# A change to a kernel

A Trainium2 kernel in Tile. Each change is traced through the code before it is run; then its result is given, and at the end why.

## The kernel

This version passes the check below. Parts that the changes do not touch are left out, as marked.

~~~python
import math
from contextlib import ExitStack
import concourse.bass as bass
import concourse.tile as tile
from concourse import mybir
from concourse.bass import ds
from concourse.masks import make_identity
from concourse._compat import with_exitstack
F32 = mybir.dt.float32
BF16 = mybir.dt.bfloat16
I32 = mybir.dt.int32
AF = mybir.ActivationFunctionType
ALU = mybir.AluOpType
AX = mybir.AxisListType
P = 128
CH = 16
ROUND = 16
RING = 64
BINS = 64
NBLK = 512
GT = 4
GL = 2
FAR = float(1 << 21)
NEG = -1e30
HUGE = 3e38
MINIT = -1e25
# ... lines 27 to 32 stand in the diff
RANK = dict(table=0, empty=0, gather=1, attend=1, prepare=2, mask=3, typed=3, late=4, query=1)
PLAN_US = None
GATHER_US = 1.31
HOP_US = 0.12
class When:
    def __init__(self):
        self.us = None
class Lock:
    def __init__(self):
        self.free, self.queue = 0.0, []
    def take(self):
        w = When()
        if self.free is None:
            self.queue.append(w)
        else:
            w.us, self.free = self.free, None
        return w
    def give(self, us):
        if self.queue:
            self.queue.pop(0).us = us
        else:
            self.free = us
class Work:
    def __init__(self, cols, rows=1.0):
        self.cols, self.rows = 4 * cols, rows
class Clock:
    SPAN, RISE, HOLD = 3.413, 0.78, 0.42
    def __init__(self):
        self.window, self.busy, self.full = 0, 0.0, False
    def run(self, us, work):
        window, busy, full = self.window, self.busy, self.full
        left = work.cols * work.rows
        while True:
            w = int(us / self.SPAN)
            if w != window:
                full = w == window + 1 and busy >= (self.HOLD if full else self.RISE) * self.SPAN
                window, busy = w, 0.0
            rate = 2400.0 if full else 1200.0
            took = min(left / rate, (w + 1) * self.SPAN - us + 1e-6)
            us, busy, left = us + took, busy + took, left - took * rate
            if left <= 1e-3:
                break
        late = 0.2 + (1.0 - work.rows) * work.cols / rate
        return us, us + late, (window, busy, full)
class Plan:
    def __init__(self, us=0.0):
        self.free = {e: us for e in ("PE", "DVE", "ACT", "POOL", "SP", "DMA")}
        self.threads, self.born = [], 0
        self.clock = Clock()
    def spawn(self, steps, rank, us=0.0):
        self.born += 1
        t = [rank, self.born, us, steps, None]
        self.threads.append(t)
        self.step(t, None)
# ... lines 87 to 91 left out
    def start(self, t):
        engines, took, needs = t[4]
        us = t[2]
        for x in needs:
            at = x.us if isinstance(x, When) else x
# ... lines 97 to 105 left out
    def run(self):
        while self.threads:
            best = None
            for t in self.threads:
                at = self.start(t)
                if at is not None:
                    key = (at[1], -1 if at[2] == "POOL" and t[0] != RANK["gather"] else t[0], t[1])
                    if best is None or key < best[0]:
                        best = (key, t, at)
            assert best is not None, "the plan is stuck"
            _, t, (end, us, e) = best
            if e == "PE":
                self.free[e], end, state = self.clock.run(us, t[4][1])
                self.clock.window, self.clock.busy, self.clock.full = state
            else:
                self.free[e] = end
            end += HOP_US
            self.step(t, (end, e) if isinstance(t[4][0], tuple) else end)
def dve_us(n):
    return 0.15 + n / 960
def act_us(n):
    return 0.14 + n / 1200
def slot_profile(n, e, tiles):
    lam = e / n
    p, below, tail = math.exp(-lam), 0.0, []
    for s in range(int(4 * lam) + 64):
        below += p
        tail.append(n * (1.0 - below))
        p *= lam / (s + 1)
    out = []
    for t in range(tiles):
        allowed = max(0.02, t * P - 2.0 * math.sqrt(t * P))
        out.append(max(4, next(s for s, x in enumerate(tail) if x <= allowed)))
    return out
@with_exitstack
def gnn_kernel(ctx: ExitStack, tc: tile.TileContext, x, src, dst, etype, ntype, Wk, Wq, Wv, Wa,
               Watt, Wmsg, pri, skip, ln_g, ln_b, ff_w, ff_b, out):
    nc = tc.nc
    N, D = x.shape
    E = src.shape[0]
    L, NT = Wk.shape[:2]
    H, RT, HS = Watt.shape[1:4]
    NTILE = -(-N // P)
    NP = NTILE * P
    KB = NBLK // P
    BL = -(-E // NBLK)
    EC = KB * BL
    EP = P * EC
    ELAST = E - (P - 1) * EC
    assert D == P and H * HS == P and 0 < ELAST <= EC and NTILE < BINS and GT * P == 512
# ... lines 156 to 161 stand in the diff
    SLOTS = sum(profile)
    assert max(profile) + 1 <= RING
    NODST = BINS * P - 1
    dram = ctx.enter_context(tc.tile_pool(name="dram", bufs=1, space=bass.MemoryType.DRAM))
    const = ctx.enter_context(tc.tile_pool(name="const", bufs=1))
    def dtile(name, shape, dt=F32):
        return dram.tile(shape, dt, tag=name, name=name)
    tables = [dtile(f"table{i}", [ROWS, ROW]) for i in range(L)]
    qrows = [dtile(f"qrows{i}", [NP, P]) for i in range(L)]
    posd = dtile("posd", [NP], I32)
    hid = dtile("hid", [NP, P])
    xperm = dtile("xperm", [NP, P])
    tyrow = dtile("tyrow", [NP])
    states = [dtile(f"state{i}", [NP, 2 * H + P]) for i in range(L)]
    recs = dtile("recs", [NP, 4], I32)
    over = dtile("over", [NP, 2], I32)
    dsort = dtile("dsort", [NBLK, BL], I32)
    csort = dtile("csort", [NBLK + 1, BL], I32)
    def ctile(name, shape, dt=F32):
        return const.tile(shape, dt, tag=name, name=name)
    ident = ctile("ident", [P, P])
    make_identity(nc, ident)
    eps = ctile("eps", [P, 1])
    nc.vector.memset(eps, EPS)
    init = ctile("init", [P, 2 * H + P])
    nc.vector.memset(init, 0.0)
    nc.vector.memset(init[:, 0:H], MINIT)
# ... lines 189 to 192 left out
    idx_all = ctile("idx_all", [P, SLOTS], I32)
    pen_all = ctile("pen_all", [P, SLOTS], BF16)
# ... lines 195 to 199 left out
    first = early.enter_context(tc.tile_pool(name="first", bufs=1))
    def load_typed(pool, name, w):
        t = pool.tile([P, NT, P], F32, tag=name, name=name)
        nc.sync.dma_start(out=t, in_=w.rearrange("t d o -> d t o"))
        return t
# ... lines 205 to 211 left out
    def load_project(pool, layer):
        wk, wv = load_typed(pool, "wk", Wk[layer]), load_typed(pool, "wv", Wv[layer])
        wq = load_typed(pool, "wq", Wq[layer])
        bk, bv = load_blocks(pool, "bk", Watt[layer]), load_blocks(pool, "bv", Wmsg[layer])
        pr = pool.tile([P, RT], F32, tag="pr", name="pr")
        for h in range(H):
            nc.sync.dma_start(out=pr[h * HS : (h + 1) * HS], in_=pri[layer, h][None, :].to_broadcast([HS, RT]))
        nc.vector.tensor_scalar(pr, pr, float(HS) ** -0.5, None, op0=ALU.mult)
        nc.vector.tensor_tensor(bk, bk, pr[:, :, None].to_broadcast(list(bk.shape)), op=ALU.mult)
        return wk, wv, wq, bk, bv
# ... lines 222 to 225 left out
    pp = prep.enter_context(tc.tile_pool(name="prep", bufs=1, side="right"))
# ... lines 227 to 236 left out
    before = pp.tile([P, 1], I32, tag="before")
# ... lines 238 to 241 left out
    nc.vector.scalar_tensor_tensor(comb, src_i, float(RT), typ_i, op0=ALU.mult, op1=ALU.add)
# ... lines 243 to 259 left out
    with tc.tile_pool(name="prep_ps", bufs=1, space=bass.MemoryType.PSUM) as pps:
# ... lines 261 to 263 left out
        nc.vector.tensor_reduce(bad, tmp, axis=AX.X, op=ALU.add)
# ... lines 265 to 275 left out
    def run(steps):
        try:
            at = steps.send(None)
            while True:
                at = steps.send((0.0, at[0][0]) if isinstance(at[0], tuple) else 0.0)
        except StopIteration as end:
            return end.value
    def load_group(pool, tag, ap, t0, n, bufs):
        t = pool.tile([P, n, P], F32, tag=f"{tag}{n}", name=tag, bufs=bufs)
        nc.sync.dma_start(out=t, in_=ap[t0 * P : (t0 + n) * P].rearrange("(j p) d -> p j d", p=P))
        return t
# ... lines 287 to 289 left out
        us = yield "PE", Work(n * P), needs
# ... lines 291 to 293 left out
    def typed(pool, tag, xT, types, M, cols, rows, opens, ends, clear, needs):
        ready, busy = [When() for _ in range(NT)], [When() for _ in range(NT)]
        masks, last = {}, [0.0]
        def mask():
            for t in range(NT):
                us = yield "DVE", dve_us(M), [*needs, busy[t - XM] if t >= XM else 0.0]
                xm = pool.tile([P, M], F32, tag=f"{tag}{M}", name=tag, bufs=XM)
                nc.vector.scalar_tensor_tensor(xm, types[:, :M], float(t), xT[:, :M], op0=ALU.is_equal, op1=ALU.mult)
                masks[t], ready[t].us, last[0] = xm, us, us
        plan.spawn(mask(), RANK["mask"])
        for t in range(NT):
            busy[t].us = yield "PE", Work(M * (len(cols) + len(rows))), [ready[t], clear]
            xm = masks.pop(t)
            if t == 0:
                for a in opens:
                    nc.tensor.matmul(a, zeros[:, :P], zeros[:, : a.shape[-1]], start=True, stop=False)
            todo = [(w, acc[:, :M], None) for w, acc in cols]
            todo += [(w, acc[:, c : c + P], slice(c, c + P)) for w, acc in rows for c in range(0, M, P)]
            for i, (w, to, c) in enumerate(todo):
                last_of = t == NT - 1 and i in ends
                if c is None:
                    nc.tensor.matmul(to, w[:, t], xm, start=False, stop=last_of)
                else:
                    nc.tensor.matmul(to, xm[:, c], w[:, t], start=False, stop=last_of)
        return busy[-1].us, last[0]
    def copied(pool, tag, acc, M, bufs, needs):
        us, e = yield ("ACT", "DVE"), (act_us(M), dve_us(M)), needs
        t = pool.tile([P, M], F32, tag=f"{tag}{M}", name=tag, bufs=bufs)
        if e == "ACT":
            nc.scalar.copy(t, acc[:, :M])
        else:
            nc.vector.tensor_copy(t, acc[:, :M])
        return t, us
    emptied = []
    def table_rows(banks, st, kT, vT, j, bk, bv, needs, free):
        nodes = slice(j * P, (j + 1) * P)
        width = 2 * HS
        per = TAB // width
        halves = [[], []]
        for t0 in range(0, RT, per):
            i = 2 * t0 // RT
            filled = halves[i]
            for kv, (cT, blk) in enumerate(((kT, bk), (vT, bv))):
                for g in range(P // width):
                    rows = slice(g * width, (g + 1) * width)
                    us = yield "PE", Work(TAB, width / P), [*needs, *emptied[-len(banks):][:1]]
                    tab = banks[len(emptied) % len(banks)]
                    nc.tensor.matmul(tab, cT[rows, nodes], blk[rows, t0 : t0 + per].rearrange("p t o -> p (t o)"),
                                     start=True, stop=True)
                    c0 = kv * P + g * width
                    done = When()
                    emptied.append(done)
                    filled.append(done)
                    def empty(to=st[:, t0 : t0 + per, c0 : c0 + width], tab=tab, done=done, us=us, i=i):
                        done.us, e = yield ("ACT", "DVE"), (act_us(TAB), dve_us(TAB)), [us, free[i]]
                        (nc.scalar.copy if e == "ACT" else nc.vector.tensor_copy)(
                            to, tab.rearrange("p (t o) -> p t o", o=width))
                    plan.spawn(empty(), RANK["empty"])
        return halves
    xperm_rows = lambda g: xperm[g[0] * P : (g[-1] + 1) * P].rearrange("(j p) d -> p j d", p=P)
    pp = keep.enter_context(tc.tile_pool(name="prep2", bufs=1, side="right"))
    qall = kp.tile([P, NTILE, P], F32, tag="qall", name="qall")
    ap = early.enter_context(tc.tile_pool(name="ap", bufs=2))
    ps = early.enter_context(tc.tile_pool(name="ps", bufs=1, space=bass.MemoryType.PSUM))
# ... lines 358 to 363 left out
    def prepare():
# ... lines 365 to 375 left out
        for t0 in range(0, NC1, CB):
# ... lines 377 to 381 left out
            for k in range(KB):
# ... lines 383 to 385 left out
                got = yield "PE", Work(n * 60), [us]
# ... lines 387 to 389 left out
        us = yield "DVE", 1.0, [got]
# ... lines 391 to 397 left out
        for t0 in range(0, NC1, CB):
# ... lines 399 to 401 left out
            for t in range(n):
                nc.gpsimd.indirect_dma_start(
                    out=part[:, t], out_offset=None, in_=dsort,
                    in_offset=bass.IndirectOffsetOnAxis(ap=blk_i[:, t0 + t : t0 + t + 1], axis=0),
                    bounds_check=NBLK - 1, oob_is_err=False)
# ... lines 407 to 413 left out
            if t0:
                yield "DVE", 0.0, [landed]
                yield from wait
            landed, wait = us + 2.5, count()
        yield "DVE", 0.0, [landed]
        yield from wait
        yield "DVE", 0.3, ()
        nc.vector.scalar_tensor_tensor(begin, blk, float(BL), begin, op0=ALU.mult, op1=ALU.add)
# ... lines 422 to 431 left out
        us = yield "DVE", 0.6, ()
# ... lines 433 to 436 left out
        us = yield "DVE", 0.2, ()
        bin_ = pp.tile([P, NTILE], F32, tag="bin_")
        nc.vector.tensor_scalar(bin_, deg, float(BINS - 1), -1.0, op0=ALU.min, op1=ALU.mult)
        got = yield "POOL", 2.0, ()
# ... lines 441 to 452 left out
        us = yield "DVE", 0.3, ()
# ... lines 454 to 458 left out
        for lhs, to in ((ones_b, total), (upper, ahead)):
            for c0 in range(0, BT, 448):
                us = yield "PE", Work(112), [us]
                n_ps = prep_bank()
                nc.tensor.matmul(n_ps[:, :448], lhs, hot_f[:, c0 : c0 + 448], start=True, stop=True)
                us = yield "ACT", act_us(448), [us]
                nc.scalar.copy(to[:, c0 : c0 + 448], n_ps[:, :448])
        yield "DVE", 2 * dve_us(BT), [us]
        upto = sp.tile([P, BT], F32, tag="upto")
        nc.vector.tensor_tensor_scan(upto, total, total, 0.0, op0=ALU.add, op1=ALU.max)
        yield "DVE", dve_us(BT), ()
        nc.vector.tensor_sub(upto, upto, total)
        yield "DVE", dve_us(BT), ()
        nc.vector.tensor_tensor(upto, upto, ahead, op=ALU.add)
        yield "DVE", dve_us(BT), ()
        nc.vector.tensor_tensor(upto, upto, hot_f, op=ALU.mult)
        yield "DVE", dve_us(BT), ()
        pos_f = pp.tile([P, NTILE], F32, tag="pos_f")
        nc.vector.tensor_reduce(pos_f, upto.rearrange("p (b t) -> p t b", b=BINS), axis=AX.X, op=ALU.add)
        us = yield "DVE", 1.0, ()
        pos = pp.tile([P, NTILE], I32, tag="pos")
        nc.vector.tensor_copy(pos, pos_f)
        nc.vector.tensor_copy(mine[:, :, 0], begin[:, :NTILE])
        nc.vector.tensor_copy(mine[:, :, 1], deg)
        nc.vector.tensor_copy(mine[:, :, 2], nid[:, :NTILE])
        nc.vector.tensor_copy(mine[:, :, 3], nt_i)
# ... lines 485 to 491 stand in the diff
            apart(s, "recs")
        got = yield "SP", 0.4, [got + 2.5]
        nc.sync.dma_start(out=posn, in_=posd.rearrange("(t p) -> p t", p=P))
        placed.us = got + 20.0
        us = yield "SP", 0.4, [us + 2.5]
        nc.sync.dma_start(out=rec, in_=recs.rearrange("(t p) c -> p t c", p=P))
        stage.close()
        sq = stage.enter_context(tc.tile_pool(name="slots", bufs=1, side="right"))
        us = yield "DVE", 0.3, [us + 8.0]
        deg_p = sq.tile([P, NTILE], F32, tag="deg_p")
        nc.vector.tensor_copy(deg_p, rec[:, :, 1])
        ty = sq.tile([P, NTILE], F32, tag="ty")
        nc.vector.tensor_copy(ty, rec[:, :, 3])
        yield "DVE", 1.7, ()
        nc.vector.memset(idx_all, 0)
        got = yield "POOL", 0.5, [us]
        slot = sq.tile([P, RING], F32, tag="slot")
        nc.gpsimd.iota(slot, pattern=[[1, RING]], base=0, channel_multiplier=0, allow_small_or_imprecise_dtypes=True)
        for g in WIDE:
            n = len(g)
            xg = sq.tile([P, GT, P], F32, tag="xg", name="xg", bufs=2)
            if g[-1] == NTILE - 1:
# ... lines 514 to 520 stand in the diff
                    bounds_check=N - 1, oob_is_err=False)
            yield "SP", 0.4, [us + 2.5]
            nc.sync.dma_start(out=xperm_rows(g), in_=xg[:, :n])
        empty = sq.tile([P, SLOTS], F32, tag="empty")
        for t in range(NTILE):
            span = slice(offset[t], offset[t] + profile[t])
            us = yield "POOL", GATHER_US, ()
            nc.gpsimd.indirect_dma_start(
                out=idx_all[:, span], out_offset=None, in_=csort,
                in_offset=bass.IndirectOffsetOnAxis(ap=rec[:, t, 0:1], axis=1),
                bounds_check=EP - 1, oob_is_err=False)
            yield "DVE", 0.2, [got]
            nc.vector.tensor_scalar(empty[:, span], slot[:, : profile[t]], deg_p[:, t : t + 1], None, op0=ALU.is_ge)
        yield "DVE", dve_us(SLOTS), ()
        nc.vector.tensor_scalar(pen_all, empty, -HUGE, HUGE, op0=ALU.mult, op1=ALU.add)
        yield "DVE", dve_us(SLOTS), ()
        nc.vector.scalar_tensor_tensor(pen_all, empty, NEG, pen_all, op0=ALU.mult, op1=ALU.add)
        many = sq.tile([P, NTILE], F32, tag="many")
        for t in range(NTILE):
            if t % 8 == 0:
                yield "DVE", 0.5, ()
            nc.vector.memset(many[:, t : t + 1], float(profile[t]))
        us = yield "DVE", 0.8, ()
        nc.vector.tensor_tensor(ov[:, :, 0], rec[:, :, 0], many, op=ALU.add)
# ... lines 545 to 547 left out
        us = yield "PE", Work(P), [us]
# ... lines 549 to 575 left out
        us = yield "DVE", dve_us(NTILE * NT), ()
# ... lines 577 to 600 left out
    wk, wv, wq, bk, bv = w0
    st = first.tile([P, RT, ROW], F32, tag="st", name="st")
# ... lines 603 to 605 left out
    HALF = GL * P
    def bank(pool, name):
        return pool.tile([P, GT * P], F32, tag=name, name=name)
    tabs, kv, xb, aq = [bank(ps, f"tab{i}") for i in range(4)], bank(ps, "kv"), bank(ps, "xb"), bank(ps, "aq")
    def load_nodes(n0, n):
        t = ap.tile([P, GL, P], F32, tag="rows", name="rows", bufs=3)
# ... lines 612 to 616 left out
        if full < n:
            left = N - n0 - full * P
            nc.sync.dma_start(out=t[:left, full], in_=x[n0 + full * P : N])
        return t
    def first_typed():
        read = []
        for i, g in enumerate(GROUPS):
            n0, n = g[0] * P, len(g)
            M = n * P
            got = yield "SP", 0.9, read[-3:][:1] if i > 2 else ()
            rows = load_nodes(n0, n)
# ... lines 628 to 635 left out
    def one_typed(i, rows, ti, got):
        g = GROUPS[i]
        n = len(g)
        M = n * P
        us = yield "DVE", dve_us(M), [got] + ([masked_at[i - 2]] if i > 1 else [])
        tf = ap.tile([P, HALF], F32, tag="types", name="types")
        nc.vector.tensor_copy(tf[:, :M], ti[:, :M])
        xT, us = yield from transposed(xb, rows, n, [got] + ([masked_at[i - 1]] if i else []))
        end, masked_at[i].us = yield from typed(
            ap, "xm", xT, tf, M, [(wk, kv[:, :HALF]), (wv, kv[:, HALF:])], [(wq, aq)],
            [kv, aq[:, :M]], (1, n + 1), queried[i - 1] if i else 0.0, [us])
        if i > 1:
            yield "SP", 0.0, [used[i - 2]]
        kT, ks = yield from copied(ap, "kT", kv[:, :HALF], M, 2, [end])
        vT, vs = yield from copied(ap, "vT", kv[:, HALF:], M, 2, [end])
        columns[i] = kT, vT
        made[i].us = max(ks, vs)
        us, e = yield ("ACT", "DVE"), (act_us(M), dve_us(M)), [end]
# ... lines 654 to 657 left out
    def first_tables():
        free = [0.0, 0.0]
        for i, g in enumerate(GROUPS):
            yield "SP", 0.0, [made[i]]
            kT, vT = columns[i]
            for j, t in enumerate(g):
                dest = tables[0][t * P * RT : (t + 1) * P * RT].rearrange("(p t) c -> p t c", t=RT)
                halves = yield from table_rows(tabs, st, kT, vT, j, bk, bv, [made[i]], free)
                free = [When(), When()]
                for c in range(2):
                    plan.spawn(send(dest, c, halves[c], free[c]), 0)
            used[i].us = plan.free["PE"]
    def send(dest, c, filled, done):
        us = yield "SP", 0.8, filled
        for s0 in (c * RT // 2, c * RT // 2 + RT // 4):
            nc.sync.dma_start(out=dest[:, s0 : s0 + RT // 4], in_=st[:, s0 : s0 + RT // 4])
        done.us = (yield "DMA", 5.4, [us]) + 2.0
    def first_queries():
        for i, g in enumerate(GROUPS):
            for t in g:
                yield "POOL", GATHER_US, [placed, queried[i]]
                s = nc.gpsimd.indirect_dma_start(
                    out=qrows[0], out_offset=bass.IndirectOffsetOnAxis(ap=posn[:, t : t + 1], axis=0),
                    in_=qall[:, t], in_offset=None, bounds_check=NP - 1, oob_is_err=False)
                apart(s, "qrows")
    plan = Plan()
    with tc.manual_schedule():
        plan.spawn(first_typed(), RANK["typed"])
        plan.spawn(first_tables(), RANK["table"])
        plan.spawn(prepare(), RANK["prepare"])
        plan.spawn(first_queries(), RANK["late"])
        plan.run()
# ... lines 690 to 718 stand in the diff
        got += 2.5
        s0, sc = 0, None
        for r in pieces:
            m = r.stop - r.start
            kk = ring[:, r, :P]
            us = yield "DVE", dve_us(m * P), [*landed[s0 : s0 + m], *needs]
            if sc is None:
                sc = sb[:, : (n + 1) * H].rearrange("p (s h) -> p s h", h=H)
            nc.vector.tensor_tensor(kk, kk, q[:, None, :].to_broadcast([P, m, P]), op=ALU.mult)
            yield "DVE", dve_us(m * P), ()
            nc.vector.tensor_reduce(sc[:, s0 : s0 + m], kk.rearrange("p s (h d) -> p s h d", h=H), axis=AX.X, op=ALU.add)
            s0 += m
        read.us = us
        yield "DVE", 3 * dve_us(n * H) + 0.2, [got]
        nc.vector.tensor_tensor(sc[:, :n], sc[:, :n], pen[:, :n, None].to_broadcast([P, n, H]), op=ALU.min)
        nc.vector.tensor_copy(sc[:, n], state[:, :H])
        top = bp.tile([P, H], F32, tag="top", name="top")
        nc.vector.tensor_reduce(top, sc.rearrange("p s h -> p h s"), axis=AX.X, op=ALU.max)
        us = yield "DVE", dve_us(n * H), ()
# ... lines 738 to 779 stand in the diff
            nc.sync.dma_start(out=over.rearrange("(t p) c -> p t c", p=P), in_=low)
            with tc.For_i(0, NP, P) as n0:
                lo = bp.tile([P, 2], I32, tag="lo", name="lo")
                nc.sync.dma_start(out=lo, in_=over[ds(n0, P)])
                wi = bp.tile([P, ROUND], I32, tag="wi", name="wi")
                nc.vector.memset(wi, 0)
                nc.gpsimd.indirect_dma_start(
                    out=wi, out_offset=None, in_=csort,
                    in_offset=bass.IndirectOffsetOnAxis(ap=lo[:, 0:1], axis=1), bounds_check=EP - 1, oob_is_err=False)
                lo_f = bp.tile([P, 1], F32, tag="lo_f", name="lo_f")
                nc.vector.tensor_copy(lo_f, lo[:, 1:2])
                no = bp.tile([P, ROUND], F32, tag="no", name="no")
                nc.gpsimd.iota(no, pattern=[[1, ROUND]], base=0, channel_multiplier=0,
                               allow_small_or_imprecise_dtypes=True)
                nc.vector.tensor_scalar(no, no, lo_f, None, op0=ALU.is_ge)
                limit = bp.tile([P, ROUND], F32, tag="limit", name="limit")
                nc.vector.tensor_scalar(limit, no, -HUGE, HUGE, op0=ALU.mult, op1=ALU.add)
                nc.vector.scalar_tensor_tensor(no, no, NEG, limit, op0=ALU.mult, op1=ALU.add)
# ... lines 798 to 862 stand in the diff
        yield "SP", 0.4, needs
# ... lines 864 to 917 stand in the diff
            s = nc.gpsimd.indirect_dma_start(
                out=out, out_offset=bass.IndirectOffsetOnAxis(ap=rec[:, t, 2:3], axis=0), in_=o[:, j], in_offset=None,
# ... lines 920 to 948 stand in the diff
        def free(m, us):
            for s in range(freed_to[0], freed_to[0] + m):
                freed[s].us = us
# ... lines 952 to 982 stand in the diff
                us = yield "DVE", 0.4 + dve_us(P), ()
                nc.vector.tensor_scalar(den, den, 1e-30, None, op0=ALU.max)
# ... lines 985 to 1003 stand in the diff
            tc.tile_pool(name="cnt_ps", bufs=1, space=bass.MemoryType.PSUM) as cps:
        def tl(name, cols, dt=F32):
            return cp.tile([P, cols], dt, tag=name, name=name)
        lanes = tl("lanes", P)
        nc.gpsimd.iota(lanes, pattern=[[1, P]], base=0, channel_multiplier=0,
                       allow_small_or_imprecise_dtypes=True)
        part = tl("part", 1)
        nc.gpsimd.iota(part, pattern=[[1, 1]], base=0, channel_multiplier=1,
# ... lines 1012 to 1021 left out
        def split(c):
            d_i = tl("d_i", 1, I32)
            nc.vector.tensor_copy(d_i, dst_i[:, ds(c, 1)])
            d_f = tl("d_f", 1)
            nc.vector.tensor_copy(d_f, d_i)
            lo_i = tl("lo_i", 1, I32)
            nc.vector.tensor_scalar(lo_i, d_i, P - 1, None, op0=ALU.bitwise_and)
            hi_i = tl("hi_i", 1, I32)
# ... lines 1030 to 1064 left out
        sums = tl("sums", NTILE)
# ... lines 1066 to 1071 left out
        nc.vector.tensor_tensor_scan(starts, none, sums, 0.0, op0=ALU.add, op1=ALU.add)
# ... lines 1073 to 1076 left out
        with tc.For_i(0, EC, 1) as c:
            d_f, oh_lo, oh_hi = split(c)
            to = tl("to", 1)
# ... lines 1080 to 1095 left out
def kernel(**inputs):
# ... lines 1097 to 1103 left out
    for name in _INS:
        a = _np.ascontiguousarray(inputs[name])
        arrays[f"in_{name}_dram"] = a
        args.append(nc.dram_tensor(f"in_{name}_dram", a.shape, _mybir.dt.from_np(a.dtype), kind="ExternalInput").ap())
    args.append(nc.dram_tensor("out_0_dram", inputs["x"].shape, F32, kind="ExternalOutput").ap())
# ... lines 1109 to 1112 left out
~~~

## The check

Each version is built for the chip and then run in the instruction-level simulator with its race detector on. The run must end, and the outputs must be finite and agree with the reference within bounds. A version can fail by a data race, a semaphore race, a deadlock, NaN or inf, wrong values, a read of memory that it has not written, or a refusal by the build. The simulator fills memory that was never written with NaN and refuses most reads of bytes that still belong to an earlier tile. Tile gives a tile its slot at its first write; tiles of one tag take their slots in the order in which the code first writes them, while other ready work may be reordered; a deadlock over slots is found when the kernel is built.

## Change 1, to the kernel above

~~~diff
--- before.py
+++ after.py
@@ -27,6 +27,10 @@
 EPS = 1e-5
 XM = 4
 MARGIN = 8.0
+RECS_US = 3.3
+XG_US = 2.4
+RINGS = (64, 96)
+XML = (4, 16)
 LATE = 40.0
 TAB = 512
 GS = 4
@@ -156,6 +160,11 @@
     ROWS = NP * RT
     ROW = 2 * P
     GROUPS = [list(range(a, min(a + GL, NTILE))) for a in range(0, NTILE, GL)]
+    LAST, a = [], 0
+    for n in [GT] * ((NTILE - 9) // GT) + [GT - 1] * ((NTILE - 9) % GT // 3) + [3, 2, 2, 1, 1]:
+        LAST.append(list(range(a, a + n)))
+        a += n
+    assert a == NTILE
     WIDE = [list(range(a, min(a + GT, NTILE))) for a in range(0, NTILE, GT)]
     profile = slot_profile(N, E, NTILE)
     offset = [sum(profile[:t]) for t in range(NTILE)]
@@ -485,7 +494,7 @@
         got = yield "SP", 0.4, [us]
         nc.sync.dma_start(out=posd.rearrange("(p t) -> p t", t=NTILE), in_=pos)
         for t in range(NTILE):
-            us = yield "POOL", GATHER_US, [us]
+            us = yield "POOL", RECS_US, [us]
             s = nc.gpsimd.indirect_dma_start(
                 out=recs, out_offset=bass.IndirectOffsetOnAxis(ap=pos[:, t : t + 1], axis=0),
                 in_=mine[:, t], in_offset=None, bounds_check=NP - 1, oob_is_err=False)
@@ -514,7 +523,7 @@
                 yield "DVE", 0.5, ()
                 nc.vector.memset(xg, 0.0)
             for j, t in enumerate(g):
-                us = yield "POOL", GATHER_US, ()
+                us = yield "POOL", XG_US, ()
                 nc.gpsimd.indirect_dma_start(
                     out=xg[:, j], out_offset=None, in_=x,
                     in_offset=bass.IndirectOffsetOnAxis(ap=rec[:, t, 2:3], axis=0),
@@ -690,29 +699,26 @@
     keep.close()
     early.close()
     ps = ctx.enter_context(tc.tile_pool(name="psl", bufs=1, space=bass.MemoryType.PSUM))
-    tabs, kv, xb, aq = [bank(ps, f"tab{i}") for i in range(3)], bank(ps, "kv"), bank(ps, "xb"), bank(ps, "aq")
-    sums, sb = bank(ps, "sums"), bank(ps, "sb")
+    tabs, ak, av, aq = [bank(ps, f"tab{i}") for i in range(3)], bank(ps, "ak"), bank(ps, "av"), bank(ps, "aq")
+    xb, sb = bank(ps, "xb"), bank(ps, "sb")
     QC = GT * P - P
-    wp = ctx.enter_context(tc.tile_pool(name="wp", bufs=1))
-    st = wp.tile([P, RT, ROW], F32, tag="st", name="st")
     g_bc = [rows_bc(f"g{i}", ln_g[i]) for i in range(L)]
     b_bc = [rows_bc(f"b{i}", ln_b[i]) for i in range(L)]
     fb_bc = rows_bc("fb", ff_b)
     fw = ctile("fw", [P, P])
     nc.sync.dma_start(out=fw, in_=ff_w)
-    rp = ctx.enter_context(tc.tile_pool(name="ring", bufs=1, side="right"))
-    ring = rp.tile([P, RING, ROW], F32, tag="ring", name="ring")
-    low = rp.tile([P, NTILE, 2], I32, tag="low", name="low")
+    low = ctile("low", [P, NTILE, 2], I32)
     bp = ctx.enter_context(tc.tile_pool(name="bp", bufs=2))
-    fp = ctx.enter_context(tc.tile_pool(name="fp", bufs=1))
-    def gather(layer, idx, s, place):
+    NG = len(LAST)
+    group_of = {t: i for i, g in enumerate(LAST) for t in g}
+    def gather(layer, ring, idx, s, place):
         nc.gpsimd.indirect_dma_start(
             out=ring[:, place], out_offset=None, in_=tables[layer],
             in_offset=bass.IndirectOffsetOnAxis(ap=idx[:, s : s + 1], axis=0),
             bounds_check=ROWS - 1, oob_is_err=False)
     def heads(t):
         return t.rearrange("p (h d) -> p h d", h=H)
-    def attend(pieces, pen, n, q, before, acc, landed, free, needs, read):
+    def attend(ring, pieces, pen, n, q, before, acc, landed, free, needs, read):
         got = yield "SP", 0.4, ()
         state = bp.tile([P, 2 * H + P], F32, tag="state", name="state")
         nc.sync.dma_start(out=state, in_=before)
@@ -738,42 +744,30 @@
         nc.vector.tensor_tensor(sc, sc, top[:, None, :].to_broadcast([P, n + 1, H]), op=ALU.subtract)
         exped = yield "ACT", act_us(n * H) + 1.28, [us]
         nc.scalar.activation(sc, sc, AF.Exp)
-        s0 = held = 0
-        left, fresh = [], True
+        yield "DVE", dve_us(n * H) + 0.7, [exped]
         den = bp.tile([P, H], F32, tag="den", name="den")
-        for r in pieces:
-            m = r.stop - r.start
-            vv = ring[:, r, P:]
-            us = yield "DVE", dve_us(m * P), [exped]
-            nc.vector.tensor_tensor(
-                vv.rearrange("p s (h d) -> p s h d", h=H), vv.rearrange("p s (h d) -> p s h d", h=H),
-                sc[:, s0 : s0 + m, :, None].to_broadcast([P, m, H, HS]), op=ALU.mult)
-            left += [slice(c, min(c + GS, r.stop)) for c in range(r.start, r.stop, GS)]
-            if m >= GS or not fresh:
-                left.sort(key=lambda c: c.start - c.stop)
-                summed = yield "PE", Work(sum(c.stop - c.start for c in left) * P), [us]
-                for c in left:
-                    nc.tensor.matmul(sums[:, : (c.stop - c.start) * P], ident, ring[:, c, P:],
-                                     start=fresh, stop=(c is left[-1] and s0 + m == n))
-                    fresh = False
-                left = []
-            s0 += m
-            held += m
-            if not left:
-                free(held, summed)
-                held = 0
-        yield "DVE", dve_us(n * H) + 0.7, [exped]
         nc.vector.tensor_reduce(den, sc[:, :n].rearrange("p s h -> p h s"), axis=AX.X, op=ALU.add)
         nc.vector.tensor_tensor(state[:, H : 2 * H], state[:, H : 2 * H], sc[:, n], op=ALU.mult)
         nc.vector.tensor_tensor(den, den, state[:, H : 2 * H], op=ALU.add)
         nc.vector.tensor_tensor(heads(acc), heads(state[:, 2 * H :]),
                                 sc[:, n, :, None].to_broadcast([P, H, HS]), op=ALU.mult)
-        us = yield "DVE", dve_us(GS * P) + 0.25, [summed]
         add = bp.tile([P, P], F32, tag="add", name="add")
-        nc.vector.tensor_reduce(add, sums.rearrange("p (j c) -> p c j", j=GS), axis=AX.X, op=ALU.add)
-        nc.vector.tensor_tensor(acc, acc, add, op=ALU.add)
+        s0 = 0
+        for r in pieces:
+            m = r.stop - r.start
+            vv = ring[:, r, P:]
+            yield "DVE", dve_us(m * P), ()
+            nc.vector.tensor_tensor(
+                vv.rearrange("p s (h d) -> p s h d", h=H), vv.rearrange("p s (h d) -> p s h d", h=H),
+                sc[:, s0 : s0 + m, :, None].to_broadcast([P, m, H, HS]), op=ALU.mult)
+            us = yield "DVE", 0.1 + m * P * 0.00172, ()
+            nc.vector.tensor_reduce(add, vv.rearrange("p s c -> p c s"), axis=AX.X, op=ALU.add)
+            free(m, us)
+            yield "DVE", dve_us(P), ()
+            nc.vector.tensor_tensor(acc, acc, add, op=ALU.add)
+            s0 += m
         return top, den
-    def attend_over(layer):
+    def attend_over(layer, ring):
         rounds = nc.values_load(n_over[0:1, 0:1], min_val=0, max_val=E // ROUND + 1)
         nc.vector.tensor_copy(low, ov)
         with tc.For_i(0, rounds, 1):
@@ -798,65 +792,96 @@
                 q = bp.tile([P, P], F32, tag="qs", name="qs", bufs=1)
                 nc.sync.dma_start(out=q, in_=qrows[layer][ds(n0, P)])
                 for i in range(ROUND):
-                    gather(layer, wi, i, i)
+                    gather(layer, ring, wi, i, i)
                 after = bp.tile([P, 2 * H + P], F32, tag="after", name="after", bufs=1)
-                top, den = run(attend([slice(0, ROUND)], no, ROUND, q, states[layer][ds(n0, P)],
+                top, den = run(attend(ring, [slice(0, ROUND)], no, ROUND, q, states[layer][ds(n0, P)],
                                       after[:, 2 * H :], [0.0] * ROUND, lambda m, us: None, (), When()))
                 nc.vector.tensor_copy(after[:, :H], top)
                 nc.vector.tensor_copy(after[:, H : 2 * H], den)
                 nc.sync.dma_start(out=states[layer][ds(n0, P)], in_=after)
             nc.vector.tensor_scalar(low[:, :, 0], low[:, :, 0], float(ROUND), None, op0=ALU.add)
             nc.vector.tensor_scalar(low[:, :, 1], low[:, :, 1], float(-ROUND), None, op0=ALU.add)
-    def norm(h, n):
+    def typed_cols(fp, xm_bufs, xT, types, M, maps, needs):
+        ready, busy = [When() for _ in range(NT)], [When() for _ in range(NT)]
+        masks = {}
+        def mask():
+            for t in range(NT):
+                us = yield "DVE", dve_us(M), [*needs, busy[t - xm_bufs] if t >= xm_bufs else 0.0]
+                xm = fp.tile([P, GT * P], F32, tag="xm", name="xm", bufs=xm_bufs)
+                nc.vector.scalar_tensor_tensor(xm[:, :M], types[:, :M], float(t), xT[:, :M], op0=ALU.is_equal, op1=ALU.mult)
+                masks[t], ready[t].us = xm, us
+        plan.spawn(mask(), RANK["mask"])
+        for t in range(NT):
+            busy[t].us = yield "PE", Work(M * len(maps)), [ready[t]]
+            xm = masks.pop(t)
+            for w, to in maps:
+                nc.tensor.matmul(to[:, :M], w[:, t], xm[:, :M], start=(t == 0), stop=(t == NT - 1))
+        return busy[-1].us
+    def copied4(fp, tag, acc, M, needs):
+        us, e = yield ("ACT", "DVE"), (act_us(M), dve_us(M)), needs
+        t = fp.tile([P, GT * P], F32, tag=tag, name=tag)
+        if e == "ACT":
+            nc.scalar.copy(t[:, :M], acc[:, :M])
+        else:
+            nc.vector.tensor_copy(t[:, :M], acc[:, :M])
+        return t, us
+    def turned(t, cT, n, needs):
+        us = yield "PE", Work(n * P), needs
+        for j in range(n):
+            nc.tensor.transpose(t[:, j * P : (j + 1) * P], cT[:, j * P : (j + 1) * P], ident)
+        return us
+    def norm(fp, h, n):
         us = yield "DVE", n * 0.55, ()
-        mv = fp.tile([P, GL, 2], F32, tag="mv", name="mv", bufs=2)
+        mv = fp.tile([P, GT, 2], F32, tag="mv", name="mv")
         for j in range(n):
             bst = fp.tile([P, 6], F32, tag="bst", name="bst", bufs=2)
             nc.vector.bn_stats(bst, h[:, j])
             nc.vector.bn_aggr(mv[:, j], bst)
         us = yield "ACT", 1.6, [us]
-        rs = fp.tile([P, GL], F32, tag="rs", name="rs", bufs=2)
+        rs = fp.tile([P, GT], F32, tag="rs", name="rs")
         nc.scalar.activation(rs[:, :n], mv[:, :n, 1], AF.Sqrt, bias=eps)
         us = yield "DVE", 0.2 + n * dve_us(P), [us]
         nc.vector.reciprocal(rs[:, :n], rs[:, :n])
         for j in range(n):
             nc.vector.tensor_scalar(h[:, j], h[:, j], mv[:, j, 0:1], rs[:, j : j + 1], op0=ALU.subtract, op1=ALU.mult)
         return us
-    NG = len(GROUPS)
-    def behind(layer, i, hag, fetched, needs, weights, wa, at):
-        g = GROUPS[i]
+    def load4(fp, tag, ap, t0, n, bufs):
+        t = fp.tile([P, GT, P], F32, tag=tag, name=tag, bufs=bufs)
+        nc.sync.dma_start(out=t[:, :n], in_=ap[t0 * P : (t0 + n) * P].rearrange("(j p) d -> p j d", p=P))
+        return t
+    def behind(fp, layer, i, hag, fetched, needs, weights, wa, at):
+        g = LAST[i]
         t0, n = g[0], len(g)
         M = n * P
         turn = locks["m"].take()
         xs, types, got = fetched
         xT, us = yield from transposed(xb, hag, n, [*needs, turn])
         at["hag"][i].us = us
-        y = aq[:, :HALF]
-        us, _ = yield from typed(fp, "xm", xT, types, M, [], [(wa, y)], [y[:, :M]], (n - 1,), 0.0, [us, got])
-        y3 = y.rearrange("p (j m) -> p j m", j=GL)[:, :n]
-        us = yield "ACT", act_us(M) + 1.28, [us] + ([at["h"][i - 2]] if i > 1 else [])
-        h = fp.tile([P, n, P], F32, tag=f"h{n}", name="h", bufs=2)
+        us = yield from typed_cols(fp, XML[layer], xT, types, M, [(wa, aq)], [us, got])
+        yT, us = yield from copied4(fp, "yT", aq, M, [us])
+        us = yield from turned(xb, yT, n, [us])
+        y3 = xb.rearrange("p (j m) -> p j m", j=GT)[:, :n]
+        us = yield "ACT", act_us(M) + 1.28, [us] + ([at["h"][i - 1]] if i else [])
+        h = fp.tile([P, GT, P], F32, tag="h", name="h")[:, :n]
         nc.scalar.activation(h, y3, AF.Tanh, scale=0.5)
         us = yield "DVE", dve_us(M), [us]
         nc.vector.scalar_tensor_tensor(h, h, 1.0, y3, op0=ALU.add, op1=ALU.mult)
-        locks["m"].give(us)
         for j, t in enumerate(g):
             xs_us = yield "ACT", 0.3, [got]
             nc.scalar.activation(xs[:, j], xs[:, j], AF.Copy, scale=beta[layer][:, t : t + 1])
             us = yield "DVE", dve_us(P), [us, xs_us]
             nc.vector.scalar_tensor_tensor(h[:, j], h[:, j], alpha[layer][:, t : t + 1], xs[:, j], op0=ALU.mult, op1=ALU.add)
-        yield from norm(h, n)
+        yield from norm(fp, h, n)
         yield "DVE", dve_us(M), ()
         nc.vector.tensor_tensor(h, h, g_bc[layer][:, None, :].to_broadcast([P, n, P]), op=ALU.mult)
         us = yield "DVE", dve_us(M), ()
         nc.vector.tensor_tensor(h, h, b_bc[layer][:, None, :].to_broadcast([P, n, P]), op=ALU.add)
-        turn = locks["m"].take()
         if layer == L - 1:
-            yield from head(i, h, [us, turn], at)
+            yield from head(fp, i, h, [us], at)
         else:
-            yield from project(i, h, types, weights, [us, turn], at)
-    def project(i, h, types, weights, needs, at):
-        g = GROUPS[i]
+            yield from project(fp, i, h, types, weights, [us], at)
+    def project(fp, i, h, types, weights, needs, at):
+        g = LAST[i]
         t0, n = g[0], len(g)
         M = n * P
         wk, wv, wq, bk, bv = weights
@@ -864,54 +889,55 @@
         nc.sync.dma_start(out=hid[t0 * P : t0 * P + M].rearrange("(j p) d -> p j d", p=P), in_=h)
         xT, us = yield from transposed(xb, h, n, needs)
         at["h"][i].us = us + 2.0
-        ak, av = kv[:, :HALF], kv[:, HALF:]
-        end, _ = yield from typed(fp, "xm", xT, types, M, [(wk, ak), (wv, av)], [(wq, aq)],
-                                [kv, aq[:, :M]], (1, n + 1), 0.0, [us])
-        if i > 1:
-            yield "SP", 0.0, [at["table"][i - 2]]
-        kT, ks = yield from copied(fp, "kT", ak, M, 2, [end])
-        vT, vs = yield from copied(fp, "vT", av, M, 2, [end])
-        q, qs = yield from copied(fp, "q", aq, M, 2, [end])
-        locks["m"].give(max(ks, vs, qs))
+        end = yield from typed_cols(fp, XML[0], xT, types, M, [(wk, ak), (wv, av), (wq, aq)], [us])
+        at["ty"][i].us = end
+        if i:
+            yield "SP", 0.0, [at["read"][i - 1]]
+        kT, ks = yield from copied4(fp, "kT", ak, M, [end])
+        vT, vs = yield from copied4(fp, "vT", av, M, [end])
         plan.spawn(next_tables(i, kT, vT, bk, bv, max(ks, vs), at), RANK["table"])
+        qT, us = yield from copied4(fp, "yT", aq, M, [end])
+        us = yield from turned(xb, qT, n, [us])
+        q, qs = yield from copied4(fp, "q", xb, M, [us])
+        locks["m"].give(qs)
         yield "SP", 0.4, [qs]
         nc.sync.dma_start(out=qrows[1][t0 * P : t0 * P + M].rearrange("(j p) d -> p j d", p=P),
-                          in_=q.rearrange("p (j d) -> p j d", d=P))
+                          in_=q.rearrange("p (j d) -> p j d", d=P)[:, :n])
     def next_tables(i, kT, vT, bk, bv, us, at):
         by_node = tables[1].rearrange("(n t) c -> n (t c)", t=RT)
         turn = locks["s"].take()
-        for j, t in enumerate(GROUPS[i]):
-            halves = yield from table_rows(tabs, st, kT, vT, j, bk, bv, [us, turn], [at["st"]] * 2)
+        for j, t in enumerate(LAST[i]):
+            halves = yield from table_rows(tabs, at["rows"], kT, vT, j, bk, bv, [us, turn], [at["st"]] * 2)
+            at["read"][i].us = plan.free["PE"] if j == len(LAST[i]) - 1 else None
             us = yield "SP", 0.0, halves[0] + halves[1]
             us = yield "POOL", GATHER_US, [us + (MARGIN if i + 2 < NG else 0.0)]
             s = nc.gpsimd.indirect_dma_start(
                 out=by_node, out_offset=bass.IndirectOffsetOnAxis(ap=rec[:, t, 2:3], axis=0),
-                in_=st.rearrange("p t c -> p (t c)"), in_offset=None, bounds_check=NP - 1, oob_is_err=False)
+                in_=at["rows"].rearrange("p t c -> p (t c)"), in_offset=None, bounds_check=NP - 1, oob_is_err=False)
             apart(s, "by_node")
             at["st"] = us + 16.0
-        at["table"][i].us = us
         locks["s"].give(us - MARGIN)
-    def head(i, h, needs, at):
-        g = GROUPS[i]
+    def head(fp, i, h, needs, at):
+        g = LAST[i]
         t0, n = g[0], len(g)
         M = n * P
         xT, us = yield from transposed(xb, h, n, needs)
-        at["h"][i].us = us
-        oT, us = yield from copied(fp, "kT", xT, M, 2, [us])
-        us = yield "PE", Work(M), [us]
-        z = kv[:, :HALF]
+        at["h"][i].us = at["ty"][i].us = us
+        oT, us = yield from copied4(fp, "kT", xT, M, [us])
+        locks["m"].give(us)
+        us = yield "PE", Work(M), [us] + ([at["z"][i - 1]] if i else [])
         for j in range(n):
-            nc.tensor.matmul(z[:, j * P : (j + 1) * P], oT[:, j * P : (j + 1) * P], fw, start=True, stop=True)
-        got = yield "SP", 0.4, ()
-        res = load_group(fp, "res", xperm, t0, n, 2)
-        us = yield "DVE", dve_us(M), [us] + ([at["out"][i - 3]] if i > 2 else [])
-        o = fp.tile([P, n, P], F32, tag=f"o{n}", name="o", bufs=3)
-        nc.vector.tensor_tensor(o, z.rearrange("p (j m) -> p j m", j=GL)[:, :n],
+            nc.tensor.matmul(av[:, j * P : (j + 1) * P], oT[:, j * P : (j + 1) * P], fw, start=True, stop=True)
+        got = yield "SP", 0.4, [at["out"][i - 2]] if i > 1 else ()
+        res = load4(fp, "res", xperm, t0, n, 2)
+        us = yield "DVE", dve_us(M), [us] + ([at["out"][i - 2]] if i > 1 else [])
+        o = fp.tile([P, GT, P], F32, tag="o", name="o", bufs=2)[:, :n]
+        nc.vector.tensor_tensor(o, av.rearrange("p (j m) -> p j m", j=GT)[:, :n],
                                 fb_bc[:, None, :].to_broadcast([P, n, P]), op=ALU.add)
-        locks["m"].give(us)
+        at["z"][i].us = us
         yield "DVE", dve_us(M), [got + 3.0]
-        nc.vector.tensor_tensor(o, o, res, op=ALU.add)
-        us = yield from norm(o, n)
+        nc.vector.tensor_tensor(o, o, res[:, :n], op=ALU.add)
+        us = yield from norm(fp, o, n)
         us += LATE if i + 2 < NG else 1.3
         for j, t in enumerate(g):
             us = yield "POOL", GATHER_US, [us]
@@ -920,29 +946,31 @@
                 bounds_check=N - 1, oob_is_err=False)
             apart(s, "out")
         at["out"][i].us = us + 2.5
-    def queries(rows, t, read, to, ready):
+    def queries(rows, j, t, read, to, ready):
         us = yield "ACT", act_us(P), [rows[1], read]
-        q = sb[:, QC:] if (profile[t] + 1) * H <= QC else kv[:, :P]
-        nc.scalar.copy(q, rows[0][:, t % GL])
+        q = sb[:, QC:] if (profile[t] + 1) * H <= QC else ak[:, :P]
+        nc.scalar.copy(q, rows[0][:, j])
         to[t] = q
         ready.us = us
-    pieces = []
-    for t in range(NTILE):
-        a, b, mine_ = offset[t], offset[t] + profile[t], []
-        while a < b:
-            m = min(b - a, CH, RING - a % RING)
-            mine_.append(slice(a % RING, a % RING + m))
-            a += m
-        pieces.append(mine_)
-    def gathers(layer, landed, freed):
+    def cut(size):
+        pieces = []
+        for t in range(NTILE):
+            a, b, mine_ = offset[t], offset[t] + profile[t], []
+            while a < b:
+                m = min(b - a, CH, size - a % size)
+                mine_.append(slice(a % size, a % size + m))
+                a += m
+            pieces.append(mine_)
+        return pieces
+    def gathers(layer, ring, size, landed, freed):
         for s in range(SLOTS):
-            us = yield "POOL", GATHER_US, [freed[s - RING]] if s >= RING else []
-            gather(layer, idx_all, s, s % RING)
+            us = yield "POOL", GATHER_US, [freed[s - size]] if s >= size else []
+            gather(layer, ring, idx_all, s, s % size)
             on_pool[0] = None
             landed[s].us = us + 2.5
-    def attends(layer, weights, wa, landed, freed):
-        at = {c: [When() for _ in GROUPS] for c in ("hag", "h", "table", "out")}
-        at["st"] = 0.0
+    def attends(fp, layer, ring, pieces, st, weights, wa, landed, freed):
+        at = {c: [When() for _ in LAST] for c in ("hag", "h", "read", "out", "z", "ty")}
+        at["st"], at["rows"] = 0.0, st
         qs, ready, read = {}, [When() for _ in range(NTILE)], [When() for _ in range(NTILE)]
         rows, past = {}, [When() for _ in range(NTILE)]
         freed_to = [0]
@@ -952,31 +980,32 @@
             freed_to[0] += m
         def load_rows(i):
             us = yield "SP", 0.4, ()
-            rows[i] = load_group(fp, "qr", qrows[layer], GROUPS[i][0], len(GROUPS[i]), 2), us + 3.0
+            rows[i] = load4(fp, "qr", qrows[layer], LAST[i][0], len(LAST[i]), 2), us + 3.0
         def ask(t):
-            plan.spawn(queries(rows[t // GL], t, (read[t - 1] if (profile[t - 1] + 1) * H <= QC else past[t - 1]) if t else 0.0,
-                               qs, ready[t]), RANK["query"],
-                       plan.free["DVE"])
+            i = group_of[t]
+            plan.spawn(queries(rows[i], t - LAST[i][0], t,
+                               (read[t - 1] if (profile[t - 1] + 1) * H <= QC else past[t - 1]) if t else 0.0,
+                               qs, ready[t]), RANK["query"], plan.free["DVE"])
         yield from load_rows(0)
         ask(0)
-        for i, g in enumerate(GROUPS):
-            if i > 2:
-                yield "SP", 0.0, [at["hag"][i - 3]]
+        for i, g in enumerate(LAST):
+            if i > 1:
+                yield "SP", 0.0, [at["hag"][i - 2]]
             n = len(g)
-            hag = fp.tile([P, n, P], F32, tag=f"hag{n}", name="hag", bufs=3)
+            hag = fp.tile([P, GT, P], F32, tag="hag", name="hag", bufs=2)
             for j, t in enumerate(g):
                 if t + 1 < NTILE:
-                    if (t + 1) % GL == 0:
+                    if group_of[t + 1] != i:
                         yield from load_rows(i + 1)
                     ask(t + 1)
                 if j == n - 1:
-                    got = yield "SP", 0.9, ()
-                    xs = load_group(fp, "xs", hid if layer else xperm, g[0], n, 3)
-                    types = fp.tile([P, n * P], F32, tag=f"types{n}", name="types", bufs=3)
-                    nc.sync.dma_start(out=types, in_=tyrow[ds(g[0] * P, n * P)][None, :].to_broadcast([P, n * P]))
+                    got = yield "SP", 0.9, [at["ty"][i - 2]] if i > 1 else ()
+                    xs = load4(fp, "xs", hid if layer else xperm, g[0], n, 2)
+                    types = fp.tile([P, GT * P], F32, tag="types", name="types", bufs=2)
+                    nc.sync.dma_start(out=types[:, : n * P], in_=tyrow[ds(g[0] * P, n * P)][None, :].to_broadcast([P, n * P]))
                 span = slice(offset[t], offset[t] + profile[t])
                 yield "SP", 0.0, [ready[t]]
-                _, den = yield from attend(pieces[t], pen_all[:, span], profile[t], qs[t],
+                _, den = yield from attend(ring, pieces[t], pen_all[:, span], profile[t], qs[t],
                                            states[layer][t * P : (t + 1) * P], hag[:, j], landed[span], free, [ready[t]],
                                            read[t])
                 past[t].us = plan.free["DVE"]
@@ -985,19 +1014,25 @@
                 nc.vector.reciprocal(den, den)
                 nc.vector.tensor_tensor(heads(hag[:, j]), heads(hag[:, j]),
                                         den[:, :, None].to_broadcast([P, H, HS]), op=ALU.mult)
-            plan.spawn(behind(layer, i, hag, (xs, types, got + 3.0), [us], weights, wa, at), RANK["typed"], us)
+            plan.spawn(behind(fp, layer, i, hag, (xs, types, got + 3.0), [us], weights, wa, at), RANK["typed"], us)
     for layer in range(L):
-        locks = {c: Lock() for c in "sm"}
-        emptied.clear()
-        attend_over(layer)
-        wa = load_typed(wp, "wa", Wa[layer])
-        weights = None if layer == L - 1 else load_project(wp, layer + 1)
-        landed, freed = [When() for _ in range(SLOTS)], [When() for _ in range(SLOTS)]
-        plan = Plan()
-        with tc.manual_schedule():
-            plan.spawn(gathers(layer, landed, freed), RANK["gather"])
-            plan.spawn(attends(layer, weights, wa, landed, freed), RANK["attend"])
-            plan.run()
+        last = layer == L - 1
+        with tc.tile_pool(name=f"wp{layer}", bufs=1) as wp, tc.tile_pool(name=f"fp{layer}", bufs=1) as fp, \
+                tc.tile_pool(name=f"ring{layer}", bufs=1, side="right") as rp:
+            locks = {c: Lock() for c in "sm"}
+            emptied.clear()
+            size = RINGS[layer]
+            ring = rp.tile([P, size, ROW], F32, tag="ring", name="ring")
+            attend_over(layer, ring)
+            wa = load_typed(wp, "wa", Wa[layer])
+            weights = None if last else load_project(wp, layer + 1)
+            st = None if last else wp.tile([P, RT, ROW], F32, tag="st", name="st")
+            landed, freed = [When() for _ in range(SLOTS)], [When() for _ in range(SLOTS)]
+            plan = Plan()
+            with tc.manual_schedule():
+                plan.spawn(gathers(layer, ring, size, landed, freed), RANK["gather"])
+                plan.spawn(attends(fp, layer, ring, cut(size), st, weights, wa, landed, freed), RANK["attend"])
+                plan.run()
 def sort_edges(tc, ident, dst_i, comb, dsort, csort, EC, NTILE, N, EP):
     nc = tc.nc
     with tc.tile_pool(name="cnt", bufs=1, side="right") as cp, \
~~~

### Trace

1. The hunks in order.
 - Constants: `RECS_US`, `XG_US` (plan times), `RINGS = (64, 96)`, `XML = (4, 16)`.
 - `LAST`: new tile grouping with an assert.
 - Two plan durations for POOL steps.
 - PSUM pool `psl`: `kv` and `sums` go, `ak` and `av` come; `low` moves to `const`; `wp`, `fp` and `ring` become per-layer pools.
 - `attend`: the PE sum over `sums` becomes a DVE multiply and reduce per piece.
 - `typed_cols`, `copied4`, `turned` and `load4` are added; `norm` loses `bufs=2` on `mv` and `rs`.
 - `behind`, `project`, `next_tables` and `head`: one hold of lock "m", tags `yT`, `kT`, `vT`, `q`, `h`, `o`, `res`.
 - `attends`: groups from `LAST`, two buffers for `hag`, `qr`, `xs`, `types`; `cut(size)`.

2. Grouping. With k = (NTILE-9)//4 and r = (NTILE-9)%4, the sum is 4k + 3·(r//3) + 9. It equals NTILE for r = 0 or 3; r = 1 or 2 would raise the assert. N is not printed, so this cannot be decided; the formula looks fitted to the one NTILE. The tail sizes 3, 2, 2, 1, 1 are all at most GT.

3. PSUM count: three `tabs`, `ak`, `av`, `aq`, `xb`, `sb` make eight banks of 512 fp32. The Trainium skill gives eight banks of 2 KiB per partition, so they fit.

4. Accumulation. `start=(t == 0)` on `ak`, `av`, `aq`: one group per bank, M at most 512. The PSUM page says a first matmul clears its bank's bits over its quadrants; with one group per bank no other partial sum is lost. In `head` the `av` products each have `start=True, stop=True` on disjoint columns, so nothing needs earlier bits.

5. Does `q` in `ak[:, :P]` get overwritten by a K projection? It is used only where `(profile[t] + 1) * H > QC`, that is above 384. `slot_profile` falls steeply after tile 0 (allowed 0.02, then about 105 nodes), so only the earliest tiles can qualify. Group 0 normally has four tiles, and `behind` for it is spawned after its last attend. The projection comes after those reads.

6. `attend`. `vv` is in SBUF and `sc` in PSUM, so the multiply has one PSUM input. `tensor_reduce(add, vv.rearrange("p s c -> p c s"))` gives [128, 128] from SBUF. `add` is written by each piece before `acc` adds it, and `acc` was written by the `heads(acc)` product. `free(m, us)` stands after the reduce, so the gather that reuses the place is emitted later. The removed `summed` wait had only the removed readers.

7. Ring by hand. Size 64: slot 64 goes to place 0 and waits `freed[0]`. A tile has at most 63 slots, so slot s-64 always belongs to an earlier tile, which frees fully. Size 96: `cut` splits at 96, pieces of at most 16; `gathers` uses `s % size` with the same size. In `attend_over` ROUND = 16 places fit either ring. The arguments of both `attend` calls match the new parameter list.

8. Lock "m". `behind` takes it once; `project` gives it at `qs`, `head` after `oT`. Each path gives once. `xb` holds the hag transpose, is read by the masks, then by `turned` as the output, then read by Tanh and the product, then takes the h transpose, again masks, then `turned` for q. Each overwrite is emitted after the reads of the one before, and the lock keeps other groups off.

9. Tags with one buffer in layer 0. `kT`/`vT` of group i wait `at["read"][i - 1]`, set after the last `table_rows` returns, so all table matmuls are emitted. `yT` second use follows the first `turned`. `h` waits `at["h"][i - 1]`. `q` is read by an SP DMA emitted soon after the lock is given; the next `q` follows a whole `behind`. `xm` with four buffers waits `busy[t - 4]`, and all matmuls of one call are emitted before the next call.

10. Two-buffer tags. `hag` waits `at["hag"][i - 2]`; `xs` and `types` wait `at["ty"][i - 2]`, set after the second typed product (layer 0) or the head transpose (layer 1), both after the last reads. `qr` of group i+1 reuses that of i-1, whose queries were all emitted, since each attend waits `ready[t]`. One-tile groups still load through `group_of[t + 1] != i`. Does `attends` wait on something that waits on it? `behind`, `next_tables` and `head` need no later attend, so no cycle shows.

11. `head` in layer 1 leaves the lock before its matmul. Could `oT` of group i+1 be first written before the `av` matmul of group i is emitted? That matmul waits `at["z"][i - 1]`, whose add waits `at["out"][i - 3]`, scattered 40 µs after its norm. Two whole groups of gathers lie between, at 1.31 µs per slot, so the matmul is normally emitted well before.

12. `mv` and `rs` now have one buffer. `norm(fp, o, n)` runs outside the lock, `norm(fp, h, n)` of the next group inside it. If the second's `bn_aggr` were emitted on DVE between the first's and its last `tensor_scalar`, the DVE queue would wait on its own later instruction: a slot deadlock. In the middle of the run groups are far apart. In the tail, `head(NG-2)` waits `at["out"][NG-4]`, about 40 µs after that norm, while `behind(NG-1)` comes about four tiles later. The window is a few µs (1.6 µs ACT step). The profile values are not printed, so overlap is possible but not shown.

13. Space in layer 1: ring 96 KiB; `xm` at most 32 KiB; `hag`, `qr`, `xs`, `types`, `res`, `o` 4 KiB each, 24 KiB; `yT`, `h`, `kT` 6 KiB. That is 158 KiB plus `wa` and constants, against about 208 KiB by the SBUF page. Layer 0: 64 KiB of ring and about 34 KiB of `fp`, plus `st` and weights, less than the about 208 KiB. `low` grows `const` by 8 bytes per tile.

14. Unwritten bytes. Every reader of the wide tiles slices `[:, :n]` or `[:, :M]` as its writer does: `res[:, :n]`, `q...[:, :n]`, `y3[:, :n]`, `mv[:, :n, 1]`, `types[:, :M]`. No unwritten column is read. `ring` places are read after their gather, by the tile dependency.

15. Weighing. No certain fault was found. The riskiest new accesses are the single `mv`/`rs` buffers outside the lock in layer 1; the distance between groups keeps them apart, with the tail the only doubtful place. The assert on `LAST` is the second doubt. The forecast is a pass, with a slot deadlock as the likeliest alternative.

Verdict before the run: it passes the check (chance of passing: 70 in 100).

### Result

The version passed the check. It also gave the right result on a Trainium2 chip.

## Why change 1 passed

A near version deadlocked:

~~~text
DeadlockException: Deadlock detected!
Tile types_16126 (needed by I-16127, InstDMACopy from kernel.py::1004) is waiting for a slot of tag 'types' (without tag= or offset=, a tile's tag is its name) of pool 'fp0' (bufs=2); all of that tag's slots are held by types_15371, types_15757.
If the tiles on a line above must be live at the same time, raise bufs= for their tag or give some of them another tag.
  line 1143, in kernel: with _tile.TileContext(nc) as tc:
~~~

From that version to this one:

~~~diff
--- before.py
+++ after.py
@@ -891,4 +891,5 @@
         at["h"][i].us = us + 2.0
         end = yield from typed_cols(fp, XML[0], xT, types, M, [(wk, ak), (wv, av), (wq, aq)], [us])
+        at["ty"][i].us = end
         if i:
             yield "SP", 0.0, [at["read"][i - 1]]
@@ -922,5 +923,5 @@
         M = n * P
         xT, us = yield from transposed(xb, h, n, needs)
-        at["h"][i].us = us
+        at["h"][i].us = at["ty"][i].us = us
         oT, us = yield from copied4(fp, "kT", xT, M, [us])
         locks["m"].give(us)
@@ -969,5 +970,5 @@
             landed[s].us = us + 2.5
     def attends(fp, layer, ring, pieces, st, weights, wa, landed, freed):
-        at = {c: [When() for _ in LAST] for c in ("hag", "h", "read", "out", "z")}
+        at = {c: [When() for _ in LAST] for c in ("hag", "h", "read", "out", "z", "ty")}
         at["st"], at["rows"] = 0.0, st
         qs, ready, read = {}, [When() for _ in range(NTILE)], [When() for _ in range(NTILE)]
@@ -999,5 +1000,5 @@
                     ask(t + 1)
                 if j == n - 1:
-                    got = yield "SP", 0.9, [at["h"][i - 2]] if i > 1 else ()
+                    got = yield "SP", 0.9, [at["ty"][i - 2]] if i > 1 else ()
                     xs = load4(fp, "xs", hid if layer else xperm, g[0], n, 2)
                     types = fp.tile([P, GT * P], F32, tag="types", name="types", bufs=2)
~~~

The tightest place is `types` with `bufs=2` in layer 0. Its tile is read by the masks of both `typed_cols` calls: one in `behind`, one in `project`. In `project`, `at["h"][i].us = us + 2.0` is set after the transpose of `h`, before the second call emits its masks.

The near version let the load of group i wait on `at["h"][i - 2]`. The plan could therefore put the DMA that first writes a third `types` tile ahead of masks still to read the first. The message fits this: `types_16126` wants a slot of pool `fp0`, the layer 0 pool, while `types_15371` and `types_15757` hold both. It does not name the blocking reads; by the code, the only reads of group i-2's tile emitted after `at["h"][i - 2]` is set are the masks of its `project`.

The passing line is `at["ty"][i].us = end`, with the load waiting on `at["ty"][i - 2]`. `end` comes from the last PE step, which needs `ready[NT-1]`, set only after the last mask is emitted. In `head` no mask follows, so `ty` and `h` share one time there; without that setting the layer 1 wait would find no time (not run).

The deciding rule, from code and message: in a manual schedule a slot's next first write must not be emitted ahead of a read of the old tile that waits, directly or through other work, for that write or for what stands behind it on its engine.

The trace in hindsight. Step 10 decided it: "`xs` and `types` wait `at["ty"][i - 2]`, set after the second typed product (layer 0)", which is the line the near version lacked. 

Step 15 ranked the single `mv`/`rs` buffers as riskiest, while the near version's run points to `types`. The result settles the open doubts for the tested inputs: the `LAST` assert in step 2, `kT` order in step 11, the tail overlap in step 12, and space in step 13. The passing version has none of these failures.

Steps 2 and 12 rested on an unprinted NTILE and profile. Step 11 rested on estimated times. Step 13's layer 0 comparison rested on unprinted NT and RT; its layer 1 parts do sum to 158 KiB.

To carry over. When a hand-ordered plan cuts a tag to two buffers, check that the event gating the third tile's load is set after the last instruction that reads the first tile in every layer's path, not after the last read of a neighbouring tile.
